# A change to a kernel

A Trainium2 kernel in raw Bass. Each change is traced through the code before it is run; then its result is given, and at the end why.

## The inputs

From the reference program:

~~~python
kernel_name = 'mk_xattn_seq_d4_seqx_r4_80d237'
~~~

The reference program's inputs, by name, type and shape:

~~~text
x: float32 [4, 512, 512]
ctx_2048: float32 [4, 512, 512]
mask_Bx1xSxS2_ff0: float32 [4, 1, 512, 512]
mask_1x1xSxS2_fc1: float32 [1, 1, 512, 512]
mask_Bx1xSxS2_ff1: float32 [4, 1, 512, 512]
L0_xattn_Wq: float32 [512, 512]
L0_xattn_bq: float32 [512]
L0_xattn_Wk: float32 [512, 128]
L0_xattn_bk: float32 [128]
L0_xattn_Wv: float32 [512, 128]
L0_xattn_bv: float32 [128]
L0_xattn_Wo: float32 [512, 512]
L0_xattn_bo: float32 [512]
L0_xattn_gamma: float32 [512]
L0_xattn_beta: float32 [512]
L1_xattn_ln1_s: float32 [512]
L1_xattn_ln1_b: float32 [512]
L1_xattn_w_qkv: float32 [512, 1536]
L1_xattn_b_qkv: float32 [1536]
L1_xattn_w_ao: float32 [512, 512]
L1_xattn_b_ao: float32 [512]
L1_xattn_ln2_s: float32 [512]
L1_xattn_ln2_b: float32 [512]
L1_xattn_w_q: float32 [512, 512]
L1_xattn_b_q: float32 [512]
L1_xattn_w_kv: float32 [512, 1024]
L1_xattn_b_kv: float32 [1024]
L1_xattn_w_co: float32 [512, 512]
L1_xattn_b_co: float32 [512]
L1_xattn_ln3_s: float32 [512]
L1_xattn_ln3_b: float32 [512]
L1_xattn_w1: float32 [512, 2048]
L1_xattn_b1: float32 [2048]
L1_xattn_w2: float32 [2048, 512]
L1_xattn_b2: float32 [512]
L2_xattn_ln1_w: float32 [512]
L2_xattn_ln1_b: float32 [512]
L2_xattn_ln2_w: float32 [512]
L2_xattn_ln2_b: float32 [512]
L2_xattn_maa_x: float32 [512]
L2_xattn_maa_w1: float32 [512, 160]
L2_xattn_maa_w2: float32 [5, 32, 512]
L2_xattn_maa_stack: float32 [1, 5, 512]
L2_xattn_time_decay: float32 [512]
L2_xattn_td_w1: float32 [512, 64]
L2_xattn_td_w2: float32 [64, 512]
L2_xattn_u: float32 [32, 16, 1]
L2_xattn_Wr: float32 [512, 512]
L2_xattn_Wk: float32 [512, 512]
L2_xattn_Wv: float32 [512, 512]
L2_xattn_Wg: float32 [512, 512]
L2_xattn_Wo: float32 [512, 512]
L2_xattn_gn_w: float32 [512]
L2_xattn_gn_b: float32 [512]
L2_xattn_ffn_maa_k: float32 [512]
L2_xattn_ffn_maa_r: float32 [512]
L2_xattn_Wfk: float32 [512, 512]
L2_xattn_Wfr: float32 [512, 512]
L2_xattn_Wfv: float32 [512, 512]
L3_xattn_ln1_w: float32 [512]
L3_xattn_ln1_b: float32 [512]
L3_xattn_ln2_w: float32 [512]
L3_xattn_ln2_b: float32 [512]
L3_xattn_maa_x: float32 [512]
L3_xattn_maa_w1: float32 [512, 160]
L3_xattn_maa_w2: float32 [5, 32, 512]
L3_xattn_maa_stack: float32 [5, 512]
L3_xattn_time_decay: float32 [512]
L3_xattn_decay_w1: float32 [512, 64]
L3_xattn_decay_w2: float32 [64, 512]
L3_xattn_faaaa: float32 [32, 16]
L3_xattn_Wr: float32 [512, 512]
L3_xattn_Wk: float32 [512, 512]
L3_xattn_Wv: float32 [512, 512]
L3_xattn_Wg: float32 [512, 512]
L3_xattn_Wo: float32 [512, 512]
L3_xattn_gn_w: float32 [512]
L3_xattn_gn_b: float32 [512]
L3_xattn_ffn_maa_k: float32 [512]
L3_xattn_ffn_maa_r: float32 [512]
L3_xattn_ffn_Wk: float32 [512, 512]
L3_xattn_ffn_Wr: float32 [512, 512]
L3_xattn_ffn_Wv: float32 [512, 512]
~~~

## The kernel

This version passes the check below. Parts that the changes do not touch are left out, as marked.

~~~python
from contextlib import ExitStack
import concourse.bass as bass
from concourse import mybir
F32 = mybir.dt.float32
F32R = mybir.dt.float32r
ALU = mybir.AluOpType
ACT = mybir.ActivationFunctionType
AX = mybir.AxisListType
P = 128
B, L, H = 4, 512, 512
C = H // P
FFN = 4
WSLOTS = 3
RING = 3
RING0 = 4
# ... lines 16 to 29 left out
for _layer in (2, 3):
    BLOCKS += [f'{n}_{_layer}' for n in ('small', 'k', 'r', 'v', 'g', 'o', 'fk', 'fr', 'fv')]
# ... lines 32 to 39 left out
    def reach(self, *label):
        self.count += 1
        assert label not in self.marks, label
        self.marks[label] = self.count
        return self.sem, 1
    def when(self, *label):
        return self.sem, (self.known[label] if self.known is not None else 1)
class Ring:
    def __init__(self, known):
        self.labels, self.known = [], known
    def take(self, *label):
        self.labels.append(label)
        n = len(self.labels) - 1
        return RING0 + n % RING, self.labels[n - RING] if n >= RING else None
    def bank(self, *label):
        return RING0 + (self.known[label] if self.known is not None else 0) % RING
SIGNALS = ['tile_ready', 'scores_ready', 'context_ready', 'mlp_ready', 'fresh_ready',
           'act_emptied', 'dve_emptied', 'exp_done', 'act_done', 'scores_taken', 'dve_done', 'inverse_done',
           'pool_done', 'normalised']
LOADS = ['x_in', 'xT_in', 'ctx_in', 'rows_in', 'mask0_in', 'mask1_in', 'mask2_in', 's0_in', 'mixers_in', 'stack0', 'stack1', 'x_stored']
def build(nc, a, known, samples=B):
# ... lines 61 to 110 left out
    xa, at = place('xa', [P, C, L + 1], at)
# ... lines 112 to 117 left out
    act_hi, at = place('act_hi', [P, 3, C, L], at, F32R)
    act_lo, _ = place('act_lo', [P, 4, C, L], low_z - 16 * C * L, F32R)
# ... lines 120 to 151 left out
    gT, at = place('gT', [P, C, L], at)
# ... lines 153 to 163 left out
    recT, _ = place('recT', [P, C, L], low_z - 16 * C * L)
    with ExitStack() as stack:
        ps = stack.enter_context(nc.psum_tensor('ps', [P, 8, 512], F32))
# ... lines 167 to 169 left out
        ring = Ring((known or {}).get('ring'))
        S = sig
        tile_ready, act_emptied, dve_emptied = S['tile_ready'], S['act_emptied'], S['dve_emptied']
        act_done, dve_done, pool_done = S['act_done'], S['dve_done'], S['pool_done']
# ... lines 174 to 184 left out
        with nc.Block() as block:
# ... lines 186 to 189 left out
            def _(dve):
                for k, (n, s) in enumerate((('bq0', 0.25), ('bq1', 32.0 ** -0.5), ('bq2', 32.0 ** -0.5))):
                    dve.tensor_scalar(scaled[:, k * C:(k + 1) * C], cols[:, COL[n]:COL[n] + C], s, None, ALU.mult)
        def evac_wait(pe, label):
            if label in (act_emptied.known or {}):
                pe.wait_ge(*act_emptied.when(*label))
            else:
                pe.wait_ge(*dve_emptied.when(*label))
        def take(pe, *label):
            bank, before = ring.take(*label)
            if before is not None:
                evac_wait(pe, before)
            return ps[:, bank, :]
# ... lines 203 to 220 left out
        for l in (2, 3):
            LAST |= {f'small_{l}': ('decay', l, 3), f'k_{l}': ('kp', l, 3),
                     f'r_{l}': ('rp', l, 3), f'v_{l}': ('vp', l, 3), f'g_{l}': ('gp', l, 2), f'o_{l}': ('wo', l, 3),
                     f'fk_{l}': ('fk', l, 3), f'fr_{l}': ('fr', l, 3), f'fv_{l}': ('fv', l, 3)}
        MLP_ORDER = [n for n in BLOCKS if n.startswith(('up', 'down'))]
        SPLIT = {n: (mlp_w, k) for k, n in enumerate(MLP_ORDER)}
        for l in (2, 3):
            SPLIT |= {f'{n}_{l}': (ffn_w, k) for k, n in enumerate(('o', 'fk', 'fr', 'fv'))}
# ... lines 229 to 239 left out
        def act_w(act, name, *first):
            buf, k = SPLIT[name]
            w_wait(act, name)
            if k >= 2:
                order = MLP_ORDER if buf is mlp_w else [f'{n}_{name[-1]}' for n in ('o', 'fk', 'fr', 'fv')]
                act.wait_ge(*used(order[k - 2]))
            for w in first:
                act.wait_ge(*w)
            nc.scalar.activation(w_parts(name)[0], weights(name), ACT.Copy).then_inc(*act_done.reach('whi', name))
# ... lines 249 to 255 left out
        def dve_w(dve, name):
            dve.wait_ge(*act_done.when('whi', name))
            high, low = w_parts(name)
            nc.vector.tensor_tensor(low, weights(name), high.bitcast(F32), ALU.subtract).then_inc(*dve_done.reach('wlo', name))
# ... lines 260 to 269 left out
        def to_N3(pe, tile, name, src, tc, fin=None, ready=None, begins=True, ends=True):
            for fc in range(C):
                if ready is not None:
                    ready(fc)
                for k, (w, x_) in enumerate(three(w_parts(name), src)):
                    m = nc.tensor.matmul(tile, x_[:, fc, tc * P:(tc + 1) * P], w[:, fc * H:(fc + 1) * H],
                                         start=(begins and fc == 0 and k == 0), stop=(ends and fc == C - 1 and k == 2))
            if fin is not None:
                m.then_inc(*fin)
            return m
# ... lines 280 to 287 left out
        def to_N(pe, tile, w, src, tc, n=H, base_=0, fin=None, ready=None):
            for fc in range(C):
                if ready is not None:
                    ready(fc)
                m = nc.tensor.matmul(tile[:, 0:n], src[:, fc, tc * P:(tc + 1) * P],
                                     w[:, fc * H + base_:fc * H + base_ + n], start=(fc == 0), stop=(fc == C - 1))
            m.then_inc(*fin)
        def dve_stats(dve, tag, tc):
            nc.vector.bn_stats(stats[:, tc, :], x[:, tc, :]).then_inc(*dve_done.reach('stats', tag, tc))
            dve.wait_ge(*dve_done.when('stats', tag, tc))
            nc.vector.bn_aggr(moments[:, tc, :], stats[:, tc, :]).then_inc(*dve_done.reach('moments', tag, tc))
        def dve_normalise(dve, tag, tc, out):
            dve.wait_ge(*pool_done.when('rstd', tag, tc))
            nc.vector.tensor_scalar(out[:, tc, :], x[:, tc, :], moments[:, tc, 0:1], rstd[:, tc:tc + 1],
                                    ALU.subtract, ALU.mult).then_inc(*dve_done.reach('xn', tag, tc))
        def dve_norm(dve, tag, out, before, after=None):
            for tc in range(C + 1):
                if tc < C:
                    before(tc)
                    dve_stats(dve, tag, tc)
                if tc > 0:
                    dve_normalise(dve, tag, tc - 1, out)
                    if after is not None:
                        after(tc - 1)
        def pool_norm(pool, tag, eps, tiles=range(C)):
            for tc in tiles:
                pool.wait_ge(*dve_done.when('moments', tag, tc))
                nc.gpsimd.tensor_scalar(varep[:, tc:tc + 1], moments[:, tc, 1:2], 1.0, eps, ALU.mult, ALU.add)\
                    .then_inc(*pool_done.reach('varep', tag, tc))
                pool.wait_ge(*pool_done.when('varep', tag, tc))
                nc.gpsimd.tensor_tensor(rstd[:, tc:tc + 1], varep[:, tc:tc + 1], minus_half[:, 0:1], ALU.pow)\
                    .then_inc(*pool_done.reach('rstd', tag, tc))
        def pe_turn(pe, tag, src, what, wait, matrix=None):
            for c in range(C):
                tile = take(pe, what, tag, c)
                for t in range(C):
                    wait(pe, c, t)
                    m = nc.tensor.transpose(tile[:, t * P:(t + 1) * P], src[:, t, c * P:(c + 1) * P],
                                            (ident if matrix is None else matrix)[:, :])
                m.then_inc(*tile_ready.reach(what, tag, c))
        def pe_norm_turn(pe, tag, src):
            def wait(pe, c, t):
# ... lines 330 to 337 stand in the diff
                if parts:
                    act.wait_ge(*act_emptied.when('lnT', tag, c))
                    nc.scalar.activation(hi[:, c, :], out[:, c, :], ACT.Copy).then_inc(*act_done.reach('srcT_hi', c))
        class Attention:
            def __init__(self, tag, hd, groups, vcols, vblk, voff, qblk, kblk, koff, src, oblk, bq, bk, scale, mask, rowbv, rowbo):
                self.tag, self.hd, self.groups, self.vcols = tag, hd, groups, vcols
                self.vblk, self.voff, self.qblk, self.kblk, self.koff = vblk, voff, qblk, kblk, koff
                self.src, self.oblk, self.bq, self.bk, self.scale, self.mask = src, oblk, bq, bk, scale, mask
                self.kt = 3 * hd
                self.rowbv, self.rowbo = rowbv, rowbo
                self.shared = groups == 8
                self.heads = 4 * groups
                self.owner = 'adad' if self.shared else 'aaaa'
            def qi(self, g):
                return g if self.shared else g % 2
            def ki(self, g):
                return 2 + g % 2
            def parts(self, kind, g):
                if kind == 'k' and self.shared:
                    return khi0[:, :], klo0[:, :]
                idx = self.qi(g) if kind == 'q' else self.ki(g)
                return hi[:, idx, :], lo[:, idx, :]
        cross_src = ctxT
        A0 = Attention(0, 16, 8, 128, 'kv0', 128, 'q0', 'kv0', 0, cross_src, 'o0', 0, 'bk0', 0.25, maskA, 0, 1)
        A1 = Attention(1, 32, 4, 512, 'v1', 0, 'q1', 'k1', 0, srcT, 'o1', 1, 'bk1', 32.0 ** -0.5, maskB, 0, 1)
        A2 = Attention(2, 32, 4, 512, 'v2', 0, 'q2', 'k2', 0, cross_src, 'o2', 2, 'bk2', 32.0 ** -0.5, maskA, 2, 3)
        def pe_q(pe, A, g, fcs=range(C), tile=None, ready=None):
            tile = take(pe, 'q', A.tag, g) if tile is None else tile
            to_T(pe, tile, weights(A.qblk), srcT, g, fcs=fcs, ready=ready, fin=tile_ready.reach('q', A.tag, g) if C - 1 in fcs else None)
            return tile
        def pe_k(pe, A, g, fcs=range(C), tile=None, ready=None):
            label = ('k', A.tag) if A.shared else ('k', A.tag, g)
            tile = take(pe, *label) if tile is None else tile
            to_T(pe, tile, weights(A.kblk), A.src, 0 if A.shared else g, base_=A.koff, fcs=fcs, ready=ready,
                 fin=tile_ready.reach(*label) if C - 1 in fcs else None)
            return tile
        def pe_values(pe, A, tiles=range(C)):
            w_wait(pe, A.vblk)
            for tc in tiles:
                to_N(pe, take(pe, 'v', A.tag, tc), weights(A.vblk), A.src, tc, n=A.vcols, base_=A.voff,
                     fin=tile_ready.reach('v', A.tag, tc))
        def pe_queries(pe, A, chunks=None):
# ... lines 380 to 382 left out
            for g in (range(4 if A.shared else 2) if chunks is None else chunks):
                pe_q(pe, A, g, ready=(lambda fc: pe.wait_ge(*act_emptied.when('lnT', f'ln{A.tag}', fc))) if A.tag > 0 and g == 0 else None)
        def pe_attention(pe, A):
# ... lines 386 to 404 left out
            for n in range(A.heads + LAG + 1):
# ... lines 406 to 412 left out
                for half in range(2):
                    pair = (2 * half, 2 * half + 1)
                    if n < A.heads and not (A.shared and half == 1):
                        for qc in (range(C) if A.shared else pair):
# ... lines 417 to 421 left out
                            nc.tensor.matmul(ps[:, qc, :], qstack[0:A.kt, g % 2, i, qc * P:(qc + 1) * P],
                                             kstack[0:A.kt, g % 2, 0 if A.shared else i, :], start=True, stop=True)\
# ... lines 424 to 439 left out
                    if 0 <= m < A.heads:
                        for kc in pair:
                            tile = take(pe, 'pT', t, m, kc)
# ... lines 443 to 451 left out
            for tc in range(C):
                to_N(pe, take(pe, 'out', t, tc), weights(A.oblk), oT, tc, fin=tile_ready.reach('out', t, tc),
# ... lines 454 to 487 left out
        def act_split(act, A, kind, g):
# ... lines 489 to 497 left out
            nc.scalar.activation(split[:, s, :], ps[:, ring.bank(*label), :], ACT.Identity, bias=bias,
                                 scale=A.scale if kind == 'q' else 1.0).then_inc(*act_emptied.reach(*label))
            if not A.shared and g >= 2:
                act.wait_ge(sems[f'stack{g % 2}'], stack_total(A, g - 2))
            act.wait_ge(*act_emptied.when(*label))
            nc.scalar.activation(A.parts(kind, g)[0], split[:, s, :], ACT.Copy).then_inc(*act_done.reach(f'{kind}hi', t, g))
        last_split = {}
        def pool_split(pool, A, kind, g):
            t, s = A.tag, 0 if kind == 'q' else 1
            high, low = A.parts(kind, g)
# ... lines 508 to 510 left out
        def act_attention(act, A):
# ... lines 512 to 521 left out
            def empty(m, kc):
# ... lines 523 to 527 left out
                nc.scalar.activation(pT[:, m % 4, kc, :], ps[:, ring.bank('pT', t, m, kc), :], ACT.Copy)\
                    .then_inc(*act_emptied.reach('pT', t, m, kc))
# ... lines 530 to 552 left out
        def dve_values(dve, A, tiles):
# ... lines 554 to 556 left out
            for tc in tiles:
                dve.wait_ge(*tile_ready.when('v', t, tc))
                tile = ps[:, ring.bank('v', t, tc), :]
# ... lines 560 to 571 left out
        def dve_attention(dve, A):
# ... lines 573 to 598 left out
            def times_mask(n, half):
                two = slice(2 * half, 2 * half + 2)
                dve.wait_ge(*S['scores_ready'].when(t, n, 2 * half + 1))
                nc.vector.tensor_tensor(ps[:, two, :], ps[:, two, :], A.mask[:, two, :], ALU.mult)\
                    .then_inc(*S['scores_taken'].reach(t, n, half))
            def empty(m, kc):
# ... lines 605 to 607 left out
                nc.vector.tensor_copy(pT[:, m % 4, kc, :], ps[:, ring.bank('pT', t, m, kc), :])\
# ... lines 609 to 627 left out
        def residual(dve, t, tc):
            dve.wait_ge(*pool_done.when('biased', t, tc))
            dve.wait_ge(*tile_ready.when('out', t, tc))
            nc.vector.tensor_tensor(x[:, tc, :], ps[:, ring.bank('out', t, tc), :], x[:, tc, :], ALU.add)\
# ... lines 632 to 638 left out
        def pool_attention(pool, A):
# ... lines 640 to 646 left out
            for n in range(1, A.heads + 1):
# ... lines 648 to 653 left out
                for qc in range(C):
                    pool.wait_ge(*S['inverse_done'].when(t, n - 1, qc // 2))
                    p = probs[:, (n - 1) % PSLOTS, qc, :]
                    nc.gpsimd.tensor_scalar(p, p, row_inv[:, (n - 1) % PSLOTS, qc:qc + 1], 1.0, ALU.mult, ALU.mult)\
                        .then_inc(*S['normalised'].reach(t, n - 1, qc))
        def pool_neg(pool, A):
# ... lines 660 to 663 left out
            for qc in range(C):
                ins = nc.gpsimd.tensor_scalar(neg[:, qc, :], A.mask[:, qc, :], -1.0, 10000.0, ALU.add, ALU.mult)
# ... lines 666 to 668 left out
        HI_AT = {'xk2': 0, 'xr2': 1, 'gated': 2, 'kk': 2}
        def mix_wait(eng, l, name, c):
            eng.wait_ge(*(dve_done if c == C - 1 and name != 'g' else pool_done).when('mix', l, name, c))
        def pe_rwkv(pe, l):
# ... lines 673 to 675 left out
            FIRST = {'k': 3, 'r': OBANK, 'v': 2}
# ... lines 677 to 683 left out
            def decay_in(fc, mixed):
                src = mix[:, MIX_AT['w'], fc, :] if mixed else xa[:, fc, 1:L + 1]
# ... lines 686 to 691 left out
            def mixing(name, c):
                f = MIX_ROW[name]
                if c == 0:
                    pe.wait_ge(*dve_done.when('z_lo', l, name))
                    pe.wait_ge(*(act_emptied.when('z', l, int(f == 4)) if name in 'vg' else act_done.when('z_hi2', l, name)))
                tile = take(pe, 'mix', l, name, c)
                nc.tensor.matmul(tile, MIX_W[l][0:96, f * H + c * P:f * H + (c + 1) * P], zstack[0:96, f, :],
                                 start=True, stop=True).then_inc(*tile_ready.reach('mix', l, name, c))
            def project(hg, name, fcs=range(C)):
                if hg == 0 and 0 in fcs:
                    w_wait(pe, f'{name}_{l}')
                tile = take(pe, f'{name}p', l, hg) if hg > 0 else ps[:, FIRST[name], :]
# ... lines 704 to 725 left out
            pe.wait_ge(*act_emptied.when('td', l))
            for c in range(C):
                nc.tensor.matmul(take(pe, 'decay', l, c), small[0:64, SMALL_TD2 + c * P:SMALL_TD2 + (c + 1) * P], tdh[:, :],
# ... lines 729 to 734 left out
            def gate(c):
                if c == 0:
                    w_wait(pe, f'g_{l}')
                to_T(pe, take(pe, 'gp', l, c), weights(f'g_{l}'), mix[:, MIX_AT['g']], c, fin=tile_ready.reach('gp', l, c),
                     ready=(lambda fc: mix_wait(pe, l, 'g', fc)) if c == 0 else None)
            def values_to_tokens(hg):
                pe.wait_ge(*act_emptied.when('vp', l, hg))
                tile = take(pe, 'vt', l, hg)
# ... lines 743 to 746 left out
            def pair_sums(hg, level):
# ... lines 748 to 750 left out
                bank, src = ((0, rk0[:, :]), (1, rk1[:, :]), (2, rk2[:, :, :, :]))[level]
                nc.tensor.matmul(ps[:, bank, 0:256 if level == 1 else 512], head_sum[:, :], src, start=True, stop=True)\
                    .then_inc(*tile_ready.reach('sums', l, hg, level))
            def pair_sums4(hg):
                pe.wait_ge(*dve_done.when('rk', l, hg, 4))
                for part in range(2):
                    nc.tensor.matmul(take(pe, 'sums4', l, hg, part), head_sum[:, :], rk4[:, 2 * part:2 * part + 2, :, :],
# ... lines 758 to 778 left out
            def keys_to_tokens(hg):
                pe.wait_ge(*dve_done.when('k8', l, hg))
                tile = take(pe, 'kt', l, hg)
                for tc in range(C):
                    m = nc.tensor.transpose(tile[:, tc * P:(tc + 1) * P], kT[:, hg % 2, tc * P:(tc + 1) * P], ident[:, :])
                m.then_inc(*tile_ready.reach('kt', l, hg))
            def fresh_state(hg):
                for level in range(3):
                    pe.wait_ge(*dve_emptied.when('sums', l, hg, level))
                pe.wait_ge(*act_emptied.when('vt', l, hg))
                pe.wait_ge(*act_emptied.when('kt', l, hg))
# ... lines 790 to 798 left out
            def from_state(hg):
                pe.wait_ge(*dve_done.when('r8', l, hg))
# ... lines 801 to 821 left out
            def variance(hg):
                pe.wait_ge(*act_done.when('sqT', l, hg))
                tile = take(pe, 'var', l, hg)
# ... lines 825 to 828 left out
            def roots_to_features(hg):
                pe.wait_ge(*(dve_done if hg == C - 1 else pool_done).when('rstd_j', l, hg))
                tile = take(pe, 'rs', l, hg)
# ... lines 832 to 835 left out
            def wo(fc, tiles=range(C)):
# ... lines 837 to 840 left out
                for tc in tiles:
                    for k, (w, x_) in enumerate(three(w_parts(f'o_{l}'), (act_hi[:, 2], act_lo[:, 2]))):
# ... lines 843 to 848 left out
                    project(hg + 1, 'krv'[n])
                else:
                    gate(n)
            for hg in range(C):
                values_to_tokens(hg)
                pair_sums(hg, 0)
                pair_sums(hg, 1)
                middle(hg, 0)
                if hg > 0:
                    tokens_to_y(hg - 1)
                pair_sums(hg, 2)
                keys_to_tokens(hg)
                if hg > 0:
                    variance(hg - 1)
                fresh_state(hg)
                pair_sums4(hg)
                bonus_low(hg)
                middle(hg, 1)
                if hg == C - 1:
                    gate(C - 1)
                if hg > 0:
                    roots_to_features(hg - 1)
                bonus_high(hg)
                from_state(hg)
                middle(hg, 2)
            wo(0, (0, 1))
            tokens_to_y(C - 1)
            wo(0, (2, 3))
            variance(C - 1)
            wo(1)
            roots_to_features(C - 1)
            wo(2)
            wo(3)
            pe_norm_turn(pe, f'f{l}', xn2)
            parts_wait(pe, f'fk_{l}')
            for fc in range(C):
                pe.wait_ge(*dve_done.when('xk2_lo', l, fc))
                for c in range(C):
                    for k, (w, x_) in enumerate(three(w_parts(f'fk_{l}'), (act_hi[:, 0], act_lo[:, 1]))):
                        m = nc.tensor.matmul(ps[:, c, :], w[:, fc * H + c * P:fc * H + (c + 1) * P], x_[:, fc, :],
                                             start=(fc == 0 and k == 0), stop=(fc == C - 1 and k == 2), skip_group_check=True)
                    if fc == C - 1:
# ... lines 891 to 907 stand in the diff
                        dve.wait_ge(*pool_done.when('prev', tag))
                    nc.vector.tensor_tensor(sx[:, c, :], xa[:, c, 0:L], xa[:, c, 1:L + 1], ALU.subtract)\
                        .then_inc(*dve_done.reach('sx', tag, c))
                for k, (at_, name, out_label) in enumerate(mixes):
                    for c in range(C + 1):
# ... lines 913 to 919 stand in the diff
                                .then_inc(*dve_done.reach(out_label, l, c))
                        if c > 0 and then is not None:
                            then(out_label, c - 1, at_)
            shift_mix(f'a{l}', ((1, 'maa_x', 'xin'),))
            if l == 2:
                dve.wait_ge(sems['s0_in'], 16)
                nc.vector.tensor_reduce(smean[:, :], s0[:, :, :], AX.X, ALU.add).then_inc(*dve_done.reach('s0_sum'))
                dve.wait_ge(*dve_done.when('s0_sum'))
                nc.vector.tensor_scalar(smean[:, :], smean[:, :], 1.0 / HS, None, ALU.mult).then_inc(*dve_done.reach('s0_mean'))
                dve.wait_ge(*dve_done.when('s0_mean'))
                nc.vector.tensor_tensor(s0c[:, :, :], s0[:, :, :], smean[:, :].unsqueeze(2).to_broadcast([P, C, HS]),
                                        ALU.subtract).then_inc(*dve_done.reach('s0c'))
            def mixed(name, chunks=range(C)):
                for c in chunks:
                    dve.wait_ge(*tile_ready.when('mix', l, name, c))
                    if name == 'v':
                        dve.wait_ge(*tile_ready.when('z', l, 1))
                    if name == 'g':
                        dve.wait_ge(*tile_ready.when('td', l))
                    nc.vector.scalar_tensor_tensor(mix[:, MIX_AT[name], c, :], ps[:, ring.bank('mix', l, name, c), :],
                                                   col(f'maa_{name}_{l}', c), sx[:, c, :], ALU.add, ALU.mult)\
                        .then_inc(*dve_emptied.reach('mix', l, name, c))
                    if c == C - 1 and name not in 'gw':
                        dve.wait_ge(*dve_emptied.when('mix', l, name, c))
                        m = mix[:, MIX_AT[name], c, :]
                        nc.vector.tensor_tensor(m, m, xa[:, c, 1:L + 1], ALU.add).then_inc(*dve_done.reach('mix', l, name, c))
            def z_low(name):
                dve.wait_ge(*act_done.when('z_hi', l, name))
                nc.vector.tensor_tensor(zstack[32:64, MIX_ROW[name], :], z[:, 'wkrvg'.index(name) % 2, :],
                                        zstack[0:32, MIX_ROW[name], :].bitcast(F32), ALU.subtract)\
                    .then_inc(*dve_done.reach('z_lo', l, name))
            z_low('w')
            z_low('k')
            mixed('w')
            z_low('r')
            mixed('k')
            z_low('v')
            mixed('r')
            mixed('v')
            z_low('g')
            def tokens(ap, t):
                return ap.rearrange('p (b two t) -> p b two t', two=2, t=t)
            def times(out, in0, in1, *label):
                nc.vector.tensor_tensor(out, in0, in1, ALU.mult).then_inc(*dve_done.reach(*label))
            def pair_products(hg):
                s = hg % 2
                k, r = kT[:, s, :], rT[:, s, :]
                dve.wait_ge(*act_emptied.when('kp', l, hg))
                dve.wait_ge(*act_emptied.when('rp', l, hg))
                if hg > 0:
                    dve.wait_ge(*S['context_ready'].when('low', l, hg - 1))
                nc.vector.scalar_tensor_tensor(rk0[:, :], r, col(f'u_{l}', hg), k, ALU.mult, ALU.mult)\
# ... lines 972 to 1002 left out
                times(r4[:, :, 1, :], r4[:, :, 1, :], w[:, :, 0].unsqueeze(2).to_broadcast(wide), 'r8', l, hg)
            def bonus(hg, level):
                v = vT[:, hg % 2, :]
                dve.wait_ge(*act_emptied.when('vp', l, hg))
                if level < 4:
# ... lines 1008 to 1015 left out
                    nc.vector.tensor_tensor(out, i0, i1, ALU.mult).then_inc(*dve_emptied.reach('sums', l, hg, level))
                    return
                for part in range(2):
                    dve.wait_ge(*tile_ready.when('sums4', l, hg, part))
                    two = slice(2 * part, 2 * part + 2)
                    i0 = ps[:, ring.bank('sums4', l, hg, part), :].rearrange('p (s b t) -> p s b t', s=2, t=4)
                    i1 = tokens(v, 4)[:, :, 0, two].rearrange('p b s -> p s b').unsqueeze(3).to_broadcast([P, 2, L // 8, 4])
                    nc.vector.tensor_tensor(rk4[:, two, :, :], i0, i1, ALU.mult)\
                        .then_inc(*dve_emptied.reach('sums4', l, hg, part))
            def states(hg):
                dve.wait_ge(*act_done.when('other', l, hg))
                for tc in range(C):
                    cut = slice(64 * tc, 64 * tc + 64)
                    ins = nc.vector.scalar_tensor_tensor(
                        fresh[:, 16 * tc:16 * tc + 16, :].rearrange('p (r b) j -> p r (b j)', r=4), ps[:, 0:4, cut],
                        masks[:, 12:13], other[:, :, cut], ALU.mult, ALU.add)
# ... lines 1032 to 1034 left out
                for j in range(HS):
                    ins = nc.vector.tensor_tensor_scan(entry[:, 1:NB, j], w8[:, hg, 0:NB - 1], fresh[:, 0:NB - 1, j],
                                                       s0c[:, hg, j:j + 1], ALU.mult, ALU.add)
                ins.then_inc(*dve_done.reach('states', l, hg))
            def spread(hg):
# ... lines 1040 to 1042 left out
                nc.vector.tensor_scalar(pairs[:, :, 1, :], entry[:, :, :], masks[:, 13:14], None, ALU.mult)\
                    .then_inc(*dve_done.reach('pairs', l, hg))
            def own_block(hg):
                dve.wait_ge(*act_done.when('y_tok', l, hg))
                y = y_tok[:, :, :, :].rearrange('p q t x -> p q (t x)')
                for b4 in range(1, 4):
                    if b4 > 1:
                        dve.wait_ge(*dve_done.when('y_tok', l, hg, b4 - 1))
                    nc.vector.scalar_tensor_tensor(y, ps[:, 0:4, b4 * P:(b4 + 1) * P], masks[:, b4:b4 + 1], y, ALU.mult, ALU.add)\
                        .then_inc(*dve_done.reach('y_tok', l, hg, b4))
            def variance_out(hg):
                dve.wait_ge(*tile_ready.when('var', l, hg))
                nc.vector.tensor_scalar(hvar[:, :, :], ps[:, ring.bank('var', l, hg), 0:C * HEADS], 1.0 / HS, 1e-5,
                                        ALU.mult, ALU.add).then_inc(*dve_emptied.reach('var', l, hg))
            def inverse_root(hg):
                dve.wait_ge(*act_done.when('root', l, hg))
                nc.vector.reciprocal(hinv[:, :, :], hroot[:, :, :]).then_inc(*dve_done.reach('root_inverse', l, hg))
                dve.wait_ge(*dve_done.when('root_inverse', l, hg))
                nc.vector.tensor_tensor(hinv[:, :, :], hvar[:, :, :], hinv[:, :, :], ALU.mult).then_inc(*dve_done.reach('root_other', l, hg))
                dve.wait_ge(*dve_done.when('root_other', l, hg))
                nc.vector.tensor_tensor(hinv[:, :, :], hinv[:, :, :], hroot[:, :, :], ALU.add).then_inc(*dve_done.reach('root_twice', l, hg))
                dve.wait_ge(*dve_done.when('root_twice', l, hg))
                nc.vector.reciprocal(hinv[:, :, :], hinv[:, :, :]).then_inc(*dve_done.reach('inverse_root', l, hg))
                dve.wait_ge(*dve_done.when('inverse_root', l, hg))
                nc.vector.tensor_scalar(rstd_j[:, :, :, :], hinv[:, :, :].unsqueeze(3).to_broadcast([P, C, HEADS, HS]), 2.0, None,
                                        ALU.mult).then_inc(*dve_done.reach('rstd_j', l, hg))
            def normalise(hg):
                dve.wait_ge(*tile_ready.when('rs', l, hg))
                nc.vector.scalar_tensor_tensor(yn[:, hg, :], yT[:, :], col(f'gn_w_{l}', hg), ps[:, ring.bank('rs', l, hg), :],
                                               ALU.mult, ALU.mult).then_inc(*dve_emptied.reach('rs', l, hg))
            def gated(c):
                dve.wait_ge(*act_emptied.when('gp', l, c))
                dve.wait_ge(*dve_emptied.when('rs', l, c))
                nc.vector.scalar_tensor_tensor(mix[:, 2, c, :], yn[:, c, :], col(f'gn_b_{l}', c), gT[:, c, :], ALU.add, ALU.mult)\
                    .then_inc(*dve_done.reach('gated', l, c))
            def low_part(name, c, place_):
                dve.wait_ge(*act_done.when(name + '_hi', l, c))
                nc.vector.tensor_tensor(act_lo[:, place_, c, :], mix[:, place_, c, :],
                                        act_hi[:, HI_AT[name], c, :].bitcast(F32), ALU.subtract)\
                    .then_inc(*dve_done.reach(name + '_lo', l, c))
            mixed('g')
            for hg in range(C):
                pair_products(hg)
                for level in range(3):
                    bonus(hg, level)
                if hg > 0:
                    variance_out(hg - 1)
                if hg == C - 1:
                    dve_w(dve, f'o_{l}')
                bonus(hg, 4)
                states(hg)
                spread(hg)
                if hg > 0:
                    normalise(hg - 1)
                if hg == C - 1:
                    gated(0)
                    low_part('gated', 0, 2)
                own_block(hg)
# ... lines 1101 to 1113 stand in the diff
                dve.wait_ge(*dve_done.when('wo', l, tc))
            dve_norm(dve, f'f{l}', xn2, add_wo)
            shift_mix(f'f{l}', ((1, 'ffn_k', 'xk2'), (2, 'ffn_r', 'xr2')), low_part)
            for c in range(C):
                low_part('kk', c, 3)
            if l == 2:
                dve.wait_ge(*act_done.when('mix_w', 3))
                nc.vector.tensor_tensor(mix_w3[64:96, :], mixers3[64:96, :], mix_w3[64:96, :].bitcast(F32), ALU.subtract)\
                    .then_inc(*dve_done.reach('mix_w', 3))
# ... lines 1123 to 1129 stand in the diff
                    .then_inc(*dve_done.reach('x', l, tc))
                dve.wait_ge(*dve_done.when('x', l, tc))
            if l == 2:
                dve_norm(dve, 'a3', xn2, add_ffn)
            else:
                for tc in range(C):
                    add_ffn(tc)
        def act_mixers(act, l):
            act.wait_ge(sems['mixers_in'], 16 * (l - 1))
            nc.scalar.activation(MIX_W[l][:, :], MIXERS[l][:, :], ACT.Copy).then_inc(*act_done.reach('mix_w', l))
        def act_rwkv(act, l):
            act_norm(act, f'a{l}', xa, f'ln1_w_{l}', f'ln1_b_{l}', shift=1)
            def mixer_in(name):
                k, f = 'wkrvg'.index(name), MIX_ROW[name]
                part, row = (0, 32 * f) if f < 4 else (1, 0)
                act.wait_ge(*tile_ready.when('z', l, part))
                src = ps[row:row + 32, part, :]
                if k >= 2:
                    act.wait_ge(*dve_done.when('z_lo', l, 'wkrvg'[k - 2]))
                nc.scalar.activation(z[:, k % 2, :], src, ACT.Tanh).then_inc(*act_done.reach('z', l, name))
                nc.scalar.activation(zstack[0:32, f, :], src, ACT.Tanh).then_inc(*act_done.reach('z_hi', l, name))
                fin = act_emptied.reach('z', l, part) if name in 'vg' else act_done.reach('z_hi2', l, name)
                nc.scalar.activation(zstack[64:96, f, :], src, ACT.Tanh).then_inc(*fin)
            FIRST = {'k': 3, 'r': OBANK, 'v': 2}
            def heads_in(hg, names=('k', 'v', 'r')):
                for name in names:
                    out = {'k': kT, 'v': vT, 'r': rT}[name]
                    act.wait_ge(*tile_ready.when(f'{name}p', l, hg))
                    bank = FIRST[name] if hg == 0 else ring.bank(f'{name}p', l, hg)
                    nc.scalar.activation(out[:, hg % 2, :], ps[:, bank, :], ACT.Copy)\
                        .then_inc(*act_emptied.reach(f'{name}p', l, hg))
            def high_part(name, c, place_, ready):
                act.wait_ge(*ready)
                nc.scalar.activation(act_hi[:, HI_AT[name], c, :], mix[:, place_, c, :], ACT.Copy)\
                    .then_inc(*act_done.reach(name + '_hi', l, c))
            for name in 'wkrv':
                mixer_in(name)
            act.wait_ge(*tile_ready.when('td', l))
            nc.scalar.activation(tdh[:, :], ps[0:64, 2, :], ACT.Tanh).then_inc(*act_emptied.reach('td', l))
            mixer_in('g')
            heads_in(0, 'k')
            for c in range(C + 1):
                if c < C:
                    act.wait_ge(*tile_ready.when('decay', l, c))
                    nc.scalar.activation(decay[:, c, :], ps[:, ring.bank('decay', l, c), :], ACT.Exp, bias=col(f'decay_{l}', c))\
                        .then_inc(*act_emptied.reach('decay', l, c))
                if c > 0:
                    act.wait_ge(*act_emptied.when('decay', l, c - 1))
# ... lines 1178 to 1181 left out
            def gate_in(c):
                act.wait_ge(*tile_ready.when('gp', l, c))
                nc.scalar.activation(gT[:, c, :], ps[:, ring.bank('gp', l, c), :], ACT.Silu)\
                    .then_inc(*act_emptied.reach('gp', l, c))
# ... lines 1186 to 1194 left out
                nc.scalar.activation(y_tok[:, :, :, :].rearrange('p q t x -> p q (t x)'), ps[:, 0:4, 0:P], ACT.Identity,
                                     scale=masks[:, 0:1]).then_inc(*act_done.reach('y_tok', l, hg))
            def y_out(hg):
                act.wait_ge(*S['context_ready'].when('y', l, hg))
                if hg > 0:
                    act.wait_ge(*dve_emptied.when('rs', l, hg - 1))
                nc.scalar.activation(sqT[:, :], ps[:, OBANK, :], ACT.Square).then_inc(*act_done.reach('sqT', l, hg))
                nc.scalar.activation(yT[:, :], ps[:, OBANK, :], ACT.Copy).then_inc(*act_done.reach('yT', l, hg))
            def value_blocks(hg):
                act.wait_ge(*tile_ready.when('vt', l, hg))
                if hg > 0:
                    act.wait_ge(*S['fresh_ready'].when(l, hg - 1))
                for b4 in range(4):
                    out = v_blocks[:, :, :, :, b4, :].rearrange('p t q two j -> p (t q two) j')
                    ins = nc.scalar.activation(out, ps[:, ring.bank('vt', l, hg), :].rearrange('p (x j) -> p x j', j=HS),
                                               ACT.Identity, scale=masks[:, b4:b4 + 1])
                    ins.then_inc(*(act_emptied.reach('vt', l, hg) if b4 == 3 else act_done.reach('v_block', l, hg, b4)))
            def spread(hg):
                act.wait_ge(*dve_done.when('states', l, hg))
                if hg > 0:
                    act.wait_ge(*tile_ready.when('yt', l, hg - 1))
                nc.scalar.activation(pairs[:, :, 0, :], entry[:, :, :], ACT.Identity, scale=masks[:, 12:13])\
                    .then_inc(*act_done.reach('pairs', l, hg))
            for hg in range(C):
                value_blocks(hg)
                if hg == C - 1:
                    act_w(act, f'o_{l}')
                middle(hg, 0)
                if hg > 0:
                    y_out(hg - 1)
                act.wait_ge(*tile_ready.when('kt', l, hg))
                nc.scalar.activation(k_tok[:, :, :], ps[:, ring.bank('kt', l, hg), :], ACT.Copy)\
                    .then_inc(*act_emptied.reach('kt', l, hg))
                act.wait_ge(*S['fresh_ready'].when(l, hg))
                nc.scalar.activation(other[:, :, :], ps[:, 0:4, 256:512], ACT.Identity,
                                     scale=masks[:, 13:14]).then_inc(*act_done.reach('other', l, hg))
                middle(hg, 1)
                if hg == C - 1:
                    gate_in(C - 1)
                spread(hg)
                if hg == C - 1:
                    high_part('gated', 0, 2, dve_done.when('gated', l, 0))
# ... lines 1237 to 1251 stand in the diff
            for c in range(C):
                high_part('xr2', c, 2, dve_done.when('xr2', l, c))
            act_w(act, f'fv_{l}')
            for c in range(C):
                act.wait_ge(*tile_ready.when('fk', l, c))
                nc.scalar.activation(mix[:, 3, c, :], ps[:, c, :], ACT.Relu).then_inc(*act_emptied.reach('fk', l, c))
                act.wait_ge(*act_emptied.when('fk', l, c))
                nc.scalar.activation(mix[:, 3, c, :], mix[:, 3, c, :], ACT.Square).then_inc(*act_done.reach('kk', l, c))
# ... lines 1260 to 1272 stand in the diff
            pool_norm(pool, f'a{l}', 1e-5)
            previous(f'a{l}', 1)
            def add_xa(name, c):
                pool.wait_ge(*dve_emptied.when('mix', l, name, c))
                m = mix[:, MIX_AT[name], c, :]
                nc.gpsimd.tensor_tensor(m, m, xa[:, c, 1:L + 1], ALU.add).then_inc(*pool_done.reach('mix', l, name, c))
            for name in 'krv':
                for c in range(C - 1):
                    add_xa(name, c)
            def decays(hg):
                pool.wait_ge(*act_done.when('w', l, hg))
                for out, in_, label in ((w2, decay, 'w2'), (w4, w2, 'w4'), (w8, w4, 'w8')):
                    two = in_[:, hg, :].rearrange('p (b two) -> p b two', two=2)
                    nc.gpsimd.tensor_tensor(out[:, hg, :], two[:, :, 0], two[:, :, 1], ALU.mult)\
                        .then_inc(*pool_done.reach(label, l, hg))
                    pool.wait_ge(*pool_done.when(label, l, hg))
            def first_entry(hg):
                if hg == 0:
                    pool.wait_ge(*dve_done.when('s0c'))
                    pool.wait_ge(*dve_emptied.when('mix', l, 'g', C - 1))
                else:
                    pool.wait_ge(*act_done.when('pairs', l, hg - 1))
                    pool.wait_ge(*dve_done.when('pairs', l, hg - 1))
                nc.gpsimd.tensor_copy(entry[:, 0, :], s0c[:, hg, :]).then_inc(*pool_done.reach('entry0', l, hg))
            def inverse_root(hg):
                pool.wait_ge(*dve_emptied.when('var', l, hg))
                nc.gpsimd.tensor_tensor(hinv[:, :, :], hvar[:, :, :], minus_half[:, :].rearrange('p (a b) -> p a b', b=HEADS),
                                        ALU.pow).then_inc(*pool_done.reach('inverse_root', l, hg))
                pool.wait_ge(*pool_done.when('inverse_root', l, hg))
                if hg > 0:
                    pool.wait_ge(*tile_ready.when('rs', l, hg - 1))
                nc.gpsimd.tensor_copy(rstd_j[:, :, :, :], hinv[:, :, :].unsqueeze(3).to_broadcast([P, C, HEADS, HS]))\
                    .then_inc(*pool_done.reach('rstd_j', l, hg))
            decays(0)
            first_entry(0)
            pool.wait_ge(*dve_done.when('r8', l, 0))
            for c in range(C):
                add_xa('g', c)
            for hg in range(1, C):
                decays(hg)
            for hg in range(1, C):
# ... lines 1314 to 1317 left out
            pool_w(pool, f'fr_{l}')
            pool_w(pool, f'fv_{l}')
# ... lines 1320 to 1335 left out
        with nc.Fori(0, samples) as b:
# ... lines 1337 to 1342 left out
            with nc.Block() as block:
                @block.tensor
                def _(pe):
# ... lines 1346 to 1355 left out
                    def up(i):
                        parts_wait(pe, f'up_{i}')
                        for c in range(C):
                            to_T3(pe, take(pe, 'up', i, c), f'up_{i}', (hi, lo), c, tile_ready.reach('up', i, c),
                                  ready=(lambda fc: pe.wait_ge(*dve_done.when('srcT_lo', fc))) if (i, c) == (0, 0) else None)
                    def down(i):
                        parts_wait(pe, f'down_{i}')
                        src = hidden_hi[:, i % 2], hidden_lo[:, i % 2]
                        for tc in range(C):
                            m = to_N3(pe, ps[:, tc, :], f'down_{i}', src, tc, begins=(i == 0), ends=(i == FFN - 1),
# ... lines 1366 to 1377 left out
                def _(act):
                    act_attention(act, A0)
                    act_norm(act, 'ln1', srcT, 'ln1_s', 'ln1_b')
# ... lines 1381 to 1385 left out
                    act_norm(act, 'ln2', srcT, 'ln2_s', 'ln2_b')
                    act_attention(act, A2)
                    act_w(act, 'up_0', S['scores_ready'].when(2, 15, C - 1))
                    act_norm(act, 'ln3', srcT, 'ln3_s', 'ln3_b', parts=True)
                    act_w(act, 'up_1')
                    for k, name in enumerate(MLP_ORDER):
                        if name.startswith('up'):
                            i = int(name[-1])
                            for c in range(C):
# ... lines 1395 to 1397 left out
                                nc.scalar.activation(hidden[:, c, :], ps[:, ring.bank('up', i, c), :],
                                                     ACT.Gelu_apprx_tanh, bias=col(f'b1_{i}', c))\
                                    .then_inc(*act_emptied.reach('up', i, c))
                                act.wait_ge(*act_emptied.when('up', i, c))
# ... lines 1402 to 1405 left out
                        if k + 2 < len(MLP_ORDER):
                            act_w(act, MLP_ORDER[k + 2])
# ... lines 1408 to 1411 left out
                def _(dve):
                    dve_attention(dve, A0)
                    def affine(tc):
                        dve.wait_ge(*dve_done.when('xn', 'ln0', tc))
                        nc.vector.tensor_tensor(xn[:, tc, :], xn[:, tc, :], rows[:, 2, :], ALU.mult)\
# ... lines 1417 to 1540 left out
    out['ring'] = {label: n for n, label in enumerate(ring.labels)}
# ... lines 1542 to 1548 left out
def _arrays(v):
# ... lines 1550 to 1575 left out
    for l in (2, 3):
# ... lines 1577 to 1584 left out
        for n, w in (('k', g('Wk')), ('r', g('Wr')), ('v', g('Wv')), ('g', g('Wg')), ('o', g('Wo')),
                     ('fk', wf['k']), ('fr', wf['r']), ('fv', wf['v'])):
# ... lines 1587 to 1621 left out
~~~

## The check

Each version is built for the chip and then run in the instruction-level simulator with its race detector on. The run must end, and the outputs must be finite and agree with the reference within bounds. A version can fail by a data race, a semaphore race, a deadlock, NaN or inf, wrong values, a read of memory that it has not written, or a refusal by the build. The simulator fills memory that was never written with NaN and refuses most reads of bytes that still belong to an earlier tile.

## Change 1, to the kernel above

~~~diff
--- before.py
+++ after.py
@@ -330,8 +330,8 @@
                 if c == 0:
                     pe.wait_ge(*dve_done.when('xn', tag, t))
             pe_turn(pe, tag, src, 'lnT', wait)
-        def act_norm(act, tag, out, wcol, bcol, shift=0, parts=False):
-            for c in range(C):
+        def act_norm(act, tag, out, wcol, bcol, shift=0, parts=False, chunks=range(C)):
+            for c in chunks:
                 act.wait_ge(*tile_ready.when('lnT', tag, c))
                 nc.scalar.activation(out[:, c, shift:shift + L], ps[:, ring.bank('lnT', tag, c), :], ACT.Identity,
                                      bias=col(bcol, c), scale=col(wcol, c)).then_inc(*act_emptied.reach('lnT', tag, c))
@@ -891,17 +891,17 @@
                         m.then_inc(*tile_ready.reach('fk', l, c))
             parts_wait(pe, f'fr_{l}')
             for tc in range(C):
-                to_N3(pe, take(pe, 'fr', l, tc), f'fr_{l}', (act_hi[:, 1], act_lo[:, 2]), tc, tile_ready.reach('fr', l, tc),
+                to_N3(pe, ps[:, RING0 + tc, :], f'fr_{l}', (act_hi[:, 1], act_lo[:, 2]), tc, tile_ready.reach('fr', l, tc),
                       ready=(lambda fc: pe.wait_ge(*dve_done.when('xr2_lo', l, fc))) if tc == 0 else None)
             parts_wait(pe, f'fv_{l}')
             for tc in range(C):
-                to_N3(pe, take(pe, 'fv', l, tc), f'fv_{l}', (act_hi[:, 2], act_lo[:, 3]), tc, tile_ready.reach('fv', l, tc),
+                to_N3(pe, ps[:, tc, :], f'fv_{l}', (act_hi[:, 2], act_lo[:, 3]), tc, tile_ready.reach('fv', l, tc),
                       ready=(lambda fc: pe.wait_ge(*dve_done.when('kk_lo', l, fc))) if tc == 0 else None)
         def dve_rwkv(dve, l):
             def shift_mix(tag, mixes, then=None):
                 def shift(c):
                     dve.wait_ge(*act_emptied.when('lnT', tag, c))
-                    if c % 2:
+                    if c % 2 and tag[0] == 'a':
                         dve.wait_ge(*pool_done.when('sx', tag, c))
                         return
                     if c == 0:
@@ -913,7 +913,7 @@
                         if c < C:
                             if k == 0:
                                 shift(c)
-                                if c % 2 == 0:
+                                if c % 2 == 0 or tag[0] == 'f':
                                     dve.wait_ge(*dve_done.when('sx', tag, c))
                             nc.vector.scalar_tensor_tensor(mix[:, at_, c, :], sx[:, c, :], col(f'{name}_{l}', c),
                                                            xa[:, c, 1:L + 1], ALU.mult, ALU.add)\
@@ -1101,13 +1101,13 @@
             gated(1)
             gated(2)
             low_part('gated', 1, 2)
+            dve_w(dve, f'fk_{l}')
             low_part('gated', 2, 2)
             variance_out(C - 1)
             inverse_root(C - 1)
             normalise(C - 1)
             gated(C - 1)
             low_part('gated', C - 1, 2)
-            dve_w(dve, f'fk_{l}')
             def add_wo(tc):
                 dve.wait_ge(*tile_ready.when('wo', l, tc))
                 nc.vector.tensor_tensor(x[:, tc, :], ps[:, tc, :], x[:, tc, :], ALU.add).then_inc(*dve_done.reach('wo', l, tc))
@@ -1123,7 +1123,7 @@
             def add_ffn(tc):
                 dve.wait_ge(*act_emptied.when('fr', l, tc))
                 dve.wait_ge(*tile_ready.when('fv', l, tc))
-                nc.vector.tensor_tensor(recT[:, tc, :], ps[:, ring.bank('fv', l, tc), :], gT[:, tc, :], ALU.mult)\
+                nc.vector.tensor_tensor(recT[:, tc, :], ps[:, tc, :], gT[:, tc, :], ALU.mult)\
                     .then_inc(*dve_emptied.reach('fv', l, tc))
                 dve.wait_ge(*dve_emptied.when('fv', l, tc))
                 nc.vector.tensor_tensor(x[:, tc, :], x[:, tc, :], recT[:, tc, :], ALU.add)\
@@ -1237,15 +1237,17 @@
                 y_tokens(hg)
                 middle(hg, 2)
             high_part('gated', 1, 2, dve_done.when('gated', l, 1))
+            act_w(act, f'fk_{l}', dve_done.when('r8', l, C - 1), tile_ready.when('kt', l, C - 1))
             y_out(C - 1)
             high_part('gated', 2, 2, dve_done.when('gated', l, 2))
             act.wait_ge(*dve_emptied.when('var', l, C - 1))
             nc.scalar.activation(hroot[:, :, :], hvar[:, :, :], ACT.Sqrt).then_inc(*act_done.reach('root', l, C - 1))
-            act_w(act, f'fk_{l}', dve_done.when('r8', l, C - 1), tile_ready.when('kt', l, C - 1))
             high_part('gated', C - 1, 2, dve_done.when('gated', l, C - 1))
-            act_norm(act, f'f{l}', xa, f'ln2_w_{l}', f'ln2_b_{l}', shift=1)
-            for c in range(C):
-                high_part('xk2', c, 1, dve_done.when('xk2', l, c))
+            for c in range(C + 2):
+                if c < C:
+                    act_norm(act, f'f{l}', xa, f'ln2_w_{l}', f'ln2_b_{l}', shift=1, chunks=(c,))
+                if c >= 2:
+                    high_part('xk2', c - 2, 1, dve_done.when('xk2', l, c - 2))
             act_w(act, f'fr_{l}')
             if l == 2:
                 act_mixers(act, 3)
@@ -1260,13 +1262,13 @@
                 high_part('kk', c, 3, act_done.when('kk', l, c))
             for tc in range(C):
                 act.wait_ge(*tile_ready.when('fr', l, tc))
-                nc.scalar.activation(gT[:, tc, :], ps[:, ring.bank('fr', l, tc), :], ACT.Sigmoid)\
+                nc.scalar.activation(gT[:, tc, :], ps[:, RING0 + tc, :], ACT.Sigmoid)\
                     .then_inc(*act_emptied.reach('fr', l, tc))
         def pool_rwkv(pool, l):
             def previous(tag, token):
                 nc.gpsimd.tensor_copy(xa[:, :, 0:1], ctxT[:, :, token:token + 1]).then_inc(*pool_done.reach('prev', tag))
                 pool.wait_ge(*pool_done.when('prev', tag))
-                for c in (1, 3):
+                for c in (1, 3) if tag[0] == 'a' else ():
                     pool.wait_ge(*act_emptied.when('lnT', tag, c))
                     nc.gpsimd.tensor_tensor(sx[:, c, :], xa[:, c, 0:L], xa[:, c, 1:L + 1], ALU.subtract)\
                         .then_inc(*pool_done.reach('sx', tag, c))
~~~

### Trace

1. The hunks in order.
- `act_norm` gains `chunks=range(C)`; default callers are unaltered.
- `fr` leaves the ring for `ps[:, RING0 + tc, :]`, banks 4 to 7. `fv` leaves it for `ps[:, tc, :]`, banks 0 to 3. Eight `take` calls per layer vanish.
- `shift` and its caller: for tags `f…`, DVE computes every chunk of `sx`.
- `dve_w` of `fk` moves up, to after `low_part('gated', 1, 2)`.
- `add_ffn` reads bank `tc`.
- ACT: `act_w` of `fk` moves before `y_out(C - 1)`. The norm of `f` is interleaved with `xk2` high parts, two chunks behind.
- The Sigmoid reads bank `RING0 + tc`.
- Pool computes odd `sx` chunks only for tags `a…`.

2. `act_norm` with `chunks=(c,)`. ACT's new order is norm 0, 1, 2, hi 0, norm 3, hi 1, hi 2, hi 3. DVE's is xk2 0, xk2 1, low 0, xk2 2, low 1, xk2 3, low 2, low 3. Does a circle form? hi 0 needs xk2 0, which needs norm 0. Norm 2 needs PE transpose 2, and norm 3 needs transpose 3, whose take waits only for `lnT` 0 to be emptied. low 0 on DVE waits for hi 0, which waits for nothing later on DVE. The last trips hi 2 and hi 3 need xk2 2 and 3, and DVE reaches xk2 3 after low 1, so after hi 1. No circle.

3. `sx` for `f`. Before, odd chunks waited on `pool_done.when('sx', tag, c)`; now that branch needs `tag[0] == 'a'`, and Pool's loop is `(1, 3) if tag[0] == 'a' else ()`. Both ends were dropped together. Chunk 1 now writes `sx` on DVE with `.then_inc(*dve_done.reach('sx', tag, c))`, and the reader waits under `c % 2 == 0 or tag[0] == 'f'`. Column 0 of `xa` is covered by the `prev` wait at c = 0. `lnT` is waited for each c. Does Pool's later write for `a3` cross DVE reads of `sx` in `f2`? It waits on `lnT a3`, which follows PE, which follows `xn a3`, which is after those reads on DVE. Closed.

4. `act_w` of `fk` moved. The name is second in its order (k = 1), so `if k >= 2` adds no wait; the explicit waits `r8` and `kt` of hg 3 travel with it. It now precedes `y_out(3)`, which writes `sqT` and `yT`. Whether the `ffn_w` slot overlaps those or `y_tok` is decided in left-out placement lines; nothing is concluded. For progress: DVE's `dve_w` waits on `whi fk`; ACT reaches it after `gated` 1, which DVE has issued already. `r8` and `kt` of hg 3 are earlier still. No circle.

5. `fr` in banks 4 to 7: what were those banks' last uses? Banks 4, 5, 6 last held `lnT f{l}`; bank 7 lies beyond the ring of three. `OBANK`'s value is not printed. PE reaches `fr` after `dve_done.when('xk2_lo', l, fc)` for fc = 0..3. `xk2_lo` 3 follows `xk2_hi` 3 on ACT, and DVE waited `act_emptied` of `lnT` 0..3 before it. If bank 7 is `OBANK`, its readers `sqT` and `yT` increment `act_done` before `xk2_hi` 3 on the same counter, so they have finished too. Closed.

6. `fv` in banks 0 to 3. ACT's Relu reads `ps[:, c, :]` for `fk`. The tc = 0 matmul into bank 0 waits `kk_lo` 0, after `kk_hi` 0, after Square 0, after Relu 0. Before tc = 1, `kk_lo` 3 has been waited for, so Relu 1 to 3 are past. Closed. Readers match: Sigmoid reads `RING0 + tc`, `add_ffn` reads `tc`. Each `to_N3` group starts its own bank with `begins=True`, so no accumulation groups share a bank.

7. The next writers of the freed banks. Before, layer 3's `take(pe, 'lnT', 'a3', c)` met `fv` labels three back, whose take had in turn met `fr`. Now the ring does not know of `fr` or `fv`, so `before` for the first `a3` take is `('lnT', 'f2', 1)`, long emptied. The waits left are those in `pe_norm_turn`: at c = 0, `xn` of `a3` for each t.

8. How far does `xn a3 0` reach? `dve_norm(dve, 'a3', xn2, add_ffn)`: trip 0 does add_ffn(0), stats 0. Trip 1 does add_ffn(1), stats 1, then normalise 0. Trip 2 does add_ffn(2), and so on. So `xn` 0 follows `act_emptied` of `fr` 0 and 1, banks 4 and 5. It does not follow `fr` 2, bank 6, or `fr` 3, bank 7. By c = 1 all four `xn` are waited for, so add_ffn(3) is past and every `fr` bank is emptied. The question narrows to the single bank of `lnT a3` c = 0: 4 or 5 is safe, 6 is not.

9. That bank is `RING0 + n % 3`, n being the takes before it. Counted from printed calls:
- A0: q 4, k 1, v 4, pT 32 × 4 = 128, out 4: 141.
- A1: `lnT` 4, q 4, k 4, v 4, pT 64, out 4: 84. A2: 84.
- MLP: `lnT` 4, up 16: 20.
- Layer 2: `lnT a2` 4, mix 20, projections 9, decay 4, gp 4, vt 4, sums4 8, kt 4, var 4, rs 4, `lnT f2` 4: 69.

The sum is 398, and 398 mod 3 is 2, giving bank 6. Several call sites are left out, and `pe_turn` carries parameters `what` and `matrix` that suggest another user. One extra group of four would give bank 4. On the printed takes the bank is 6.

10. The bank 6 pair then is: ACT `nc.scalar.activation(gT[:, tc, :], ps[:, RING0 + tc, :], ACT.Sigmoid)` at tc = 2, and PE's transpose t = 0 into `tile[:, 0:128]` after `xn a3 0`. Does another wait order them? Pool's `rstd a3 0` waits `moments a3 0`, before add_ffn(2). PE's own `fv` waits, `kk_lo`, precede Sigmoid on ACT, because `kk` high parts come before the `fr` loop. Nothing printed orders them. The Trainium skill's page on PSUM says a TensorE write and a ScalarE read on one bank and quadrant must be kept apart by semaphores. In time the Sigmoid probably ends well before, but that is not an order.

11. Banks 0 to 3 and 7 in layer 3: PE has waited `xn a3` 3, after add_ffn(3), so after the last `fv` read and `fr` 3's Sigmoid. Those close.

12. Weighing: the interleaving, `sx` and `fk` progress close; the weight overlay cannot be decided. The unguarded reuse of bank 6 by the first `a3` transpose is the one fault the printed lines support, resting on a take count with some call sites unseen. The forecast is a data race between the Sigmoid read of `fr` 2 and that transpose; a different hidden count would let the version pass.

Verdict before the run: it fails with a data race (chance of passing: 45 in 100).

### Result

The version failed with a data race.

~~~text
PsumBankConflict: PSUM bank conflict (core 0): PE WRITE(ps) and the earlier Activation READ(ps) both use PSUM bank 6, partitions 0-31, and nothing orders them: the earlier instruction is Activation instruction #680 and engine PE is only synchronized with Activation instructions through #679.
Prior Instruction I-7694 : ACT Activation wait:S[tile_ready]>=431 out=[dt.float32@gT_124_set+1024:[[2048, 128], [1, 512]]] in=[dt.float32@ps_set+3072:[[4096, 128], [1, 512]], 0, 1, 0] func=ActivationFunctionType.Sigmoid  update:S[act_emptied]++1
Current Instruction I-4870 :  PE Matmult wait:S[dve_done]>=360 out=[dt.float32@ps_set+3072:[[4096, 128], [1, 128]]] in=[dt.float32@ident_59_set:[[128, 128], [1, 128]], dt.float32@xn2_91_set:[[2048, 128], [1, 128]]] start_tensor_calc=True stop_tensor_calc=True is_transpose=True tile_size=(128, 128) tile_position=(0, 0) 
~~~

## Trying a fix

Steps 7 to 10 found it: Activation #680 is the Sigmoid on `fr` 2 (offset 3072 = 6 × 512, bank 6), #679 that on `fr` 1, and I-4870 the first `a3` transpose. PE needs the ring's lost wait; closing `pe_rwkv` with it covers banks 4 to 7.

~~~diff
--- before.py
+++ after.py
@@ -897,5 +897,6 @@
             for tc in range(C):
                 to_N3(pe, ps[:, tc, :], f'fv_{l}', (act_hi[:, 2], act_lo[:, 3]), tc, tile_ready.reach('fv', l, tc),
-                      ready=(lambda fc: pe.wait_ge(*dve_done.when('kk_lo', l, fc))) if tc == 0 else None)
+                       ready=(lambda fc: pe.wait_ge(*dve_done.when('kk_lo', l, fc))) if tc == 0 else None)
+            pe.wait_ge(*act_emptied.when('fr', l, C - 1))
         def dve_rwkv(dve, l):
             def shift_mix(tag, mixes, then=None):
~~~

ACT increments `act_emptied` in order, so the count of `fr` C - 1 covers all four Sigmoids before any later PE write. No circle forms: those Sigmoids need only `fr` and `fk` products that PE issued before the wait. Later increments follow the counted ones on ACT. The remaining risk is a second fault in layer 3 or in the left-out weight placement, which the stop at the first conflict may have hidden; a pass is likely. Chance of passing: 88 in 100.

The patched version passed the check.

The run confirms that the added wait orders PE after the Sigmoids; the patched version was not run on a chip. It cures the fault. The first `a3` transpose now also waits for `fr` 3, though `fr` 2 would do for bank 6. The forecast's "need only `fr` and `fk` products" is too narrow: ACT first passes waits on DVE's `xr2` and `w_wait` for `fv`.

## Why change 1 failed

The deciding rule is that two engines' accesses to one PSUM bank and quadrant need an order. The Trainium skill's PSUM page says that TensorE writing and ScalarE reading one bank and quadrant at once raises a collision error, and that the colliding read mostly returns wrong data.

Before the change the ring gave that order: the first `a3` take met `fv` 1, and PE's earlier take of `fv` 1 had waited for `fr` 2.

Whether the two overlap in time on a chip was not tried.

The trace in hindsight. The trace's forecast was right. Steps 8 to 10 decided it. Step 9's printed takes recount to 141 + 84 + 84 + 20 + 69 = 398, residue 2, bank 6. The count rests on the printed calls, with some call sites left out; the message confirms the bank, not the total.

Step 7 is too wide: "`take(pe, 'lnT', 'a3', c)` met `fv` labels three back" holds for c = 0, 1, 2 (`fv` 1, 2, 3); c = 3 met `lnT` `a3` 0. Its next clause, "whose take had in turn met `fr`", holds for `fv` 1 and 2 (`fr` 2 and 3); the take of `fv` 3 met `fv` 0.

Step 4 left the `ffn_w` overlay open. The repair does not touch it and the patched version passes, so the check finds no fault there. The circles ruled out in steps 2 and 4 do not occur either.

To carry over. When PSUM tiles leave a ring for fixed banks that the ring still hands out, find the first later take of each bank and check that its writer waits for every reader of the fixed tile. A wait on a pipelined producer may cover only the first few of those readers.
